# A change to a kernel

A Trainium2 kernel in Tile for eight cores. Each change is traced through the code before it is run; then its result is given, and at the end why.

## The inputs

From the reference program:

~~~python
kernel_name = 'mk_prb_d1_jaxref_r8_7a434a'
_drawn_inputs = setup_float32
def setup_float32(seed: int=0):
    np.random.seed(seed)
    _w = jnp.asarray
    def _L0_attn_setup():
        import jax, jax.numpy as jnp
        import numpy as np
        B, N, D = (8, 128, 512)
        H = 8
        HEAD_DIM = D // H
        E = HEAD_DIM // H
        key = jax.random.key(0)
        ks = jax.random.split(key, 7)
        s = 0.02
        return {'x': jax.random.normal(ks[0], (B, N, D), dtype=jnp.float32), 'Wqk_w': jax.random.normal(ks[1], (2 * HEAD_DIM, D), dtype=jnp.float32) * s, 'Wqk_b': jnp.zeros((2 * HEAD_DIM,), dtype=jnp.float32), 'Wv_w': jax.random.normal(ks[2], (HEAD_DIM, D), dtype=jnp.float32) * s, 'Wv_b': jnp.zeros((HEAD_DIM,), dtype=jnp.float32), 'Wo_w': jax.random.normal(ks[3], (D, HEAD_DIM), dtype=jnp.float32) * s, 'Wo_b': jnp.zeros((D,), dtype=jnp.float32)}
    _L0_attn_in = _L0_attn_setup()
    def _L0_ffn_setup():
        import jax, jax.numpy as jnp
        import numpy as np
        TOP_K = 2
        key = jax.random.key(0)
        k0, k1, k2 = jax.random.split(key, 3)
        B, S, D, H, E = (4, 256, 512, 512, 8)
        sc = 1.0 / np.sqrt(D).astype(np.float32)
        x = jax.random.normal(k0, (B, S, D), dtype=jnp.float32)
        W_gate = jax.random.normal(k1, (D, E), dtype=jnp.float32) * sc
        b_gate = jnp.zeros((E,), dtype=jnp.float32)
        W_e = jax.random.normal(k2, (E, D, H), dtype=jnp.float32) * sc
        b_e = jnp.zeros((E, H), dtype=jnp.float32)
        return {'x': x, 'W_gate': W_gate, 'b_gate': b_gate, 'W_e': W_e, 'b_e': b_e}
    _L0_ffn_in = _L0_ffn_setup()
    _d = {'L0_attn_x': _L0_attn_in['x'], 'L0_attn_Wqk_w': _L0_attn_in['Wqk_w'], 'L0_attn_Wqk_b': _L0_attn_in['Wqk_b'], 'L0_attn_Wv_w': _L0_attn_in['Wv_w'], 'L0_attn_Wv_b': _L0_attn_in['Wv_b'], 'L0_attn_Wo_w': _L0_attn_in['Wo_w'], 'L0_attn_Wo_b': _L0_attn_in['Wo_b'], 'L0_ffn_W_gate': _L0_ffn_in['W_gate'], 'L0_ffn_b_gate': _L0_ffn_in['b_gate'], 'L0_ffn_W_e': _L0_ffn_in['W_e'], 'L0_ffn_b_e': _L0_ffn_in['b_e']}
    _x0 = _d['L0_attn_x']
    _d['L0_attn_x'] = jax.random.normal(jax.random.fold_in(jax.random.key(0), 1), (4, 512, 512), dtype=_x0.dtype)
    del _x0
    return _d
def setup_float32(seed=0):
    import zlib
    import numpy as np
    out = dict(_drawn_inputs(seed))
    spreads = {'L0_attn_Wqk_b': (0.0, 0.8),
     'L0_attn_Wv_b': (0.0, 0.8),
     'L0_attn_Wo_b': (0.0, 0.1),
     'L0_ffn_b_gate': (0.0, 0.1),
     'L0_ffn_b_e': (0.0, 0.1)}
    factors = {'L0_attn_Wqk_w': 8.0, 'L0_attn_Wv_w': 8.0, 'L0_attn_Wo_w': 8.0}
    for name, (base, spread) in spreads.items():
        noise = np.random.default_rng([zlib.crc32(name.encode()), seed]).standard_normal(out[name].shape)
        drawn = base * np.exp(spread * noise) if base else spread * noise
        out[name] = jnp.asarray(drawn.astype(out[name].dtype))
    for name, factor in factors.items():
        out[name] = (out[name] * factor).astype(out[name].dtype)
    return out
def setup_inputs():
    return {k: jnp.asarray(v).astype(jnp.bfloat16) for k, v in setup_float32(0).items()}
~~~

## The kernel

This version passes the check below.

~~~python
import concourse.bass as bass
from contextlib import ExitStack
from concourse import mybir
from concourse.libnrt import (
    PhysicalAddress,
    get_dma_mask_from_physical,
    logical_to_physical_core_id,
)
from concourse.masks import make_identity
BF = mybir.dt.bfloat16
F32 = mybir.dt.float32
ALU = mybir.AluOpType
ACT = mybir.ActivationFunctionType
AX = mybir.AxisListType
BIG = 1.0e30
A_EX = (1, 3, 5, 7)
D_EX = (0, 2, 4, 6)
PARTS = ((0, 0, 512), (1, 0, 256), (1, 256, 512))
def input_shard_spec():
    return {"L0_attn_x": (("core_a", "core_b"), None, None)}
def kernel(tc, ins, outs):
    nc = tc.nc
    x = ins["L0_attn_x"]
    out = outs[0]
    b_e = ins["L0_ffn_b_e"]
    own = nc.sync.snap(nc.sync.partition_id() % 2)
    with ExitStack() as st:
        cp = st.enter_context(tc.tile_pool(name="const", bufs=1))
        wk = st.enter_context(tc.tile_pool(name="work", bufs=4))
        ps = st.enter_context(tc.tile_pool(name="ps", bufs=2, space=bass.MemoryType.PSUM))
        def zt(name, shape=(128, 512), dt=F32):
            return ps.tile(list(shape), dt, name=name, tag="z")
        def mt(name, shape=(128, 512), dt=F32):
            return ps.tile(list(shape), dt, name=name, tag="m")
        X = cp.tile([128, 4, 512], BF, name="X")
        WqkN = cp.tile([128, 512], BF, name="WqkN")
        WvN = cp.tile([64, 512], BF, name="WvN")
        WoN = cp.tile([128, 4, 64], BF, name="WoN")
        Wall = cp.tile([128, 4, 200], BF, name="Wall")
        WoA = cp.tile([128, 512], BF, name="WoA")
        Bbf = cp.tile([128, 200], BF, name="Bbf")
        Bbc = cp.tile([128, 200], F32, name="Bbc")
        NB = cp.tile([128, 4, 512], BF, name="NB")
        R = cp.tile([128, 4, 512], BF, name="R")
        We = [cp.tile([128, 4, 512], BF, name=f"We{e}") for e in range(8)]
        ones = cp.tile([128, 512], BF, name="ones")
        nc.vector.memset(ones[:], 1.0)
        ident = cp.tile([128, 128], BF, name="ident")
        make_identity(nc, ident[:])
        def load_we(e):
            nc.sync.dma_start(out=We[e][:], in_=ins["L0_ffn_W_e"][e].rearrange("(c p) h -> p c h", p=128))
        nc.scalar.dma_start(out=WqkN[:], in_=ins["L0_attn_Wqk_w"][:, :])
        nc.sync.dma_start(
            out=X[:, 0:2, :],
            in_=x[0, bass.ds(own * 256, 256), :].rearrange("(t p) d -> p t d", p=128),
        )
        nc.sync.dma_start(
            out=X[:, 2:4, :],
            in_=x[0, bass.ds(256 - own * 256, 256), :].rearrange("(t p) d -> p t d", p=128),
        )
        nc.scalar.dma_start(out=WvN[:], in_=ins["L0_attn_Wv_w"][:, :])
        nc.scalar.dma_start(
            out=Wall[:, :, 192:200],
            in_=ins["L0_ffn_W_gate"][:, :].rearrange("(c p) e -> p c e", p=128),
        )
        nc.scalar.dma_start(
            out=Bbf[:, 0:128], in_=ins["L0_attn_Wqk_b"][None, :].to_broadcast([128, 128])
        )
        nc.scalar.dma_start(
            out=Bbf[:, 128:192], in_=ins["L0_attn_Wv_b"][None, :].to_broadcast([128, 64])
        )
        nc.scalar.dma_start(
            out=Bbf[:, 192:200], in_=ins["L0_ffn_b_gate"][None, :].to_broadcast([128, 8])
        )
        nc.vector.memset(R[:], 0.0)
        nc.gpsimd.affine_select(
            out=R[:], in_=R[:], pattern=[[-2, 4], [0, 512]], base=-65, channel_multiplier=1,
            compare_op=ALU.not_equal, fill=-BIG,
        )
        QK = cp.tile([128, 4, 2, 8, 32], BF, name="QK")
        nc.vector.memset(QK[:], 0.0)
        nc.vector.memset(QK[:, :, 1, :, 24:25], 1.0)
        NG = cp.tile([128, 2, 128], BF, name="NG")
        nc.vector.memset(NG[:], 0.0)
        nc.vector.memset(NG[:, :, 72:73], 0.5)
        nc.vector.memset(WoA[:], 0.0)
        OG = cp.tile([128, 2, 128], BF, name="OG")
        nc.vector.memset(OG[:], 0.0)
        for e in D_EX:
            nc.vector.memset(OG[:, :, 64 + e:65 + e], 0.5)
        nc.vector.memset(OG[:, :, 72:73], 1.0)
        V = cp.tile([128, 4, 8, 9], BF, name="V")
        nc.vector.memset(V[:], 8.0)
        mhalf = cp.tile([128, 2], F32, name="mhalf")
        nc.gpsimd.memset(mhalf[:], -0.5)
        every = []
        for t, lo, hi in PARTS:
            ev = cp.tile([128, 8, hi - lo], BF, name=f"every{len(every)}")
            nc.gpsimd.memset(ev[:].rearrange("p r d -> p (r d)").bitcast(F32), 0.0)
            every.append(ev)
        nc.sync.dma_start(
            out=R[72:73, :, :], in_=b_e.rearrange("(a q) h -> q a h", q=2)[1:2, :, :]
        )
        load_we(1)
        nc.sync.dma_start(
            out=WoN[:], in_=ins["L0_attn_Wo_w"][:, :].rearrange("(c p) j -> p c j", p=128)
        )
        load_we(3)
        nc.sync.dma_start(out=WoA[64:72, :], in_=b_e[:, :])
        nc.sync.dma_start(out=WoA[72:73, :], in_=ins["L0_attn_Wo_b"][None, :])
        load_we(5)
        load_we(7)
        nc.sync.dma_start(
            out=NB[:],
            in_=b_e.rearrange("(a q) h -> q a h", q=2)[0:1, :, :].to_broadcast([128, 4, 512]),
        )
        for e in D_EX:
            load_we(e)
        cc = st.enter_context(
            tc.collective(
                replica_groups=[list(range(8))], shared_outs=[ev[:] for ev in every], sems=len(PARTS)
            )
        )
        pw = zt("pw")
        for _ in range(8):
            nc.tensor.matmul(pw[:], lhsT=ones[:, 0:128], rhs=ones[:], start=True, stop=True)
        pq = mt("pq", (128, 4, 128), BF)
        for c in range(4):
            nc.tensor.transpose(pq[:, c, :], WqkN[:, c * 128:(c + 1) * 128], ident[:])
        for j in range(2):
            nc.vector.tensor_copy(
                Wall[:, :, j * 64:(j + 1) * 64],
                pq[:].rearrange("p c (a q) -> p c q a", q=2)[:, :, j, :],
            )
        pv = mt("pv", (128, 4, 64), BF)
        for c in range(4):
            nc.tensor.transpose(pv[:, c, :], WvN[:, c * 128:(c + 1) * 128], ident[0:64, 0:64])
        nc.vector.tensor_copy(Wall[:, :, 128:192], pv[:])
        nc.gpsimd.tensor_copy(
            Bbc[:, 0:128].rearrange("p (q a) -> p q a", q=2),
            Bbf[:, 0:128].rearrange("p (a q) -> p q a", q=2),
        )
        nc.gpsimd.tensor_copy(Bbc[:, 128:200], Bbf[:, 128:200])
        pS = mt("pS", (128, 200))
        for c in range(4):
            nc.tensor.matmul(pS[:], lhsT=ones[:, 0:128], rhs=Wall[:, c, :], start=c == 0, stop=c == 3)
        S = cp.tile([128, 200], F32, name="S")
        nc.scalar.copy(S[:], pS[:])
        xT = cp.tile([128, 4, 4, 128], BF, name="xT")
        xnT = cp.tile([128, 2, 4, 128], BF, name="xnT")
        mv = cp.tile([128, 4, 2], F32, name="mv")
        ve = cp.tile([128, 4], F32, name="ve")
        rs = cp.tile([128, 4], F32, name="rs")
        nm = cp.tile([128, 4], F32, name="nm")
        F = cp.tile([128, 4, 200], F32, name="F")
        sel = cp.tile([128, 2, 8], F32, name="sel")
        NST = cp.tile([128, 2, 128], BF, name="NST")
        KT = cp.tile([128, 2, 512], BF, name="KT")
        QT = cp.tile([128, 2, 256], BF, name="QT")
        QM = cp.tile([128, 2, 2, 128], BF, name="QM")
        for tp in range(2):
            tt = slice(2 * tp, 2 * tp + 2)
            for t in (2 * tp, 2 * tp + 1):
                pt = zt("pt", (128, 4, 128), BF)
                for c in range(4):
                    nc.tensor.transpose(pt[:, c, :], X[:, t, c * 128:(c + 1) * 128], ident[:])
                nc.scalar.copy(xT[:, t], pt[:])
                bs = wk.tile([128, 6], F32, name="bs")
                nc.vector.bn_stats(bs[:], X[:, t, :])
                nc.vector.bn_aggr(mv[:, t, :], bs[:])
            nc.vector.tensor_scalar(ve[:, tt], mv[:, tt, 1], 1e-5, None, op0=ALU.add)
            nc.gpsimd.tensor_tensor(rs[:, tt], ve[:, tt], mhalf[:], op=ALU.pow)
            nc.vector.tensor_scalar(nm[:, tt], mv[:, tt, 0], -1.0, None, op0=ALU.mult)
            pU = mt("pU", (128, 2, 200))
            for i in range(2):
                t = 2 * tp + i
                for c in range(4):
                    nc.tensor.matmul(
                        pU[:, i, :], lhsT=xT[:, t, c, :], rhs=Wall[:, c, :], start=c == 0, stop=c == 3
                    )
            for i in range(2):
                t = 2 * tp + i
                A = wk.tile([128, 200], F32, name="A")
                nc.vector.scalar_tensor_tensor(
                    A[:], S[:], nm[:, t:t + 1], pU[:, i, :], op0=ALU.mult, op1=ALU.add
                )
                nc.vector.scalar_tensor_tensor(
                    F[:, t, :], A[:], rs[:, t:t + 1], Bbc[:], op0=ALU.mult, op1=ALU.add
                )
            Fk = F[:, tt, 64:128].rearrange("p t (h e) -> p t h e", e=8)
            nc.scalar.copy(QK[:, tt, 1, :, 0:8], Fk)
            nc.vector.tensor_tensor(QK[:, tt, 1, :, 16:24], Fk, QK[:, tt, 1, :, 0:8], op=ALU.subtract)
            nc.gpsimd.tensor_copy(QK[:, tt, 1, :, 8:16], Fk)
            if tp == 0:
                Fq = F[:, tt, 0:64].rearrange("p t (h e) -> p t h e", e=8)
                nc.scalar.copy(QK[:, tt, 0, :, 0:8], Fq)
                nc.vector.tensor_tensor(QK[:, tt, 0, :, 8:16], Fq, QK[:, tt, 0, :, 0:8], op=ALU.subtract)
                nc.gpsimd.tensor_copy(QK[:, tt, 0, :, 16:24], Fq)
            nc.gpsimd.tensor_copy(V[:, tt, :, 0:8], F[:, tt, 128:192].rearrange("p t (h e) -> p t h e", e=8))
        def flip(dst, src, ts, g):
            p = mt("pf", (128, len(ts), 128), BF)
            for i, t in enumerate(ts):
                nc.tensor.transpose(
                    p[:, i, :], QK[:, t, src, 4 * g:4 * g + 4, :].rearrange("p h r -> p (h r)"), ident[:]
                )
            nc.scalar.copy(dst, p[:].rearrange("p t k -> p (t k)"))
        for g in range(2):
            flip(QT[:, g, :], 0, (0, 1), g)
            flip(KT[:, g, :], 1, (0, 1, 2, 3), g)
        P = cp.tile([128, 2, 8, 4, 128], BF, name="P")
        OT = cp.tile([128, 2, 128], BF, name="OT")
        def scores(t):
            for g in range(2):
                for hp in range(2):
                    sc = ps.tile([128, 2, 512], F32, name="sc")
                    for i in range(2):
                        b = 32 * (2 * hp + i)
                        nc.tensor.matmul(
                            sc[:, i, :], lhsT=QT[b:b + 32, g, t * 128:(t + 1) * 128],
                            rhs=KT[b:b + 32, g, :], start=True, stop=True, tile_position=(b, 0),
                        )
                    h = 4 * g + 2 * hp
                    nc.vector.tensor_reduce(
                        QK[:, t, 0, h:h + 2, 24:25].rearrange("p h o -> p (h o)"), sc[:],
                        axis=AX.X, op=ALU.max, negate=True,
                    )
            p = mt("pf", (128, 2, 128), BF)
            for g in range(2):
                nc.tensor.transpose(
                    p[:, g, :], QK[:, t, 0, 4 * g:4 * g + 4, :].rearrange("p h r -> p (h r)"), ident[:]
                )
            nc.scalar.copy(QM[:, t], p[:])
        def probs(t):
            for g in range(2):
                for hp in range(2):
                    sc = ps.tile([128, 2, 4, 128], F32, name="sc")
                    for kt in range(4):
                        for i in range(2):
                            b = 32 * (2 * hp + i)
                            nc.tensor.matmul(
                                sc[:, i, kt, :], lhsT=KT[b:b + 32, g, kt * 128:(kt + 1) * 128],
                                rhs=QM[b:b + 32, t, g, :], start=True, stop=True, tile_position=(b, 0),
                            )
                    h = 4 * g + 2 * hp
                    nc.scalar.activation(
                        P[:, t, h:h + 2].rearrange("p i k q -> p i (k q)"),
                        sc[:].rearrange("p i k q -> p i (k q)"), ACT.Exp,
                    )
            pO = mt("pO", (128, 8, 9))
            for h in range(8):
                for kt in range(4):
                    nc.tensor.matmul(
                        pO[:, h, :], lhsT=P[:, t, h, kt, :], rhs=V[:, kt, h, :], start=kt == 0, stop=kt == 3
                    )
            rc = wk.tile([128, 8, 1], F32, name="rc")
            nc.vector.reciprocal(rc[:], pO[:, :, 8:9])
            nc.vector.tensor_tensor(
                OG[:, t, 0:64].rearrange("p (h e) -> p h e", e=8), pO[:, :, 0:8],
                rc[:].to_broadcast([128, 8, 8]), op=ALU.mult,
            )
            pg = mt("pg", (128, 128), BF)
            nc.tensor.transpose(pg[:], OG[:, t, :], ident[:])
            nc.vector.tensor_copy(OT[:, t, :], pg[:])
        scores(0)
        scores(1)
        for t in range(2):
            xn = wk.tile([128, 512], BF, name="xn")
            nc.vector.tensor_scalar(
                xn[:], X[:, t, :], mv[:, t, 0:1], rs[:, t:t + 1], op0=ALU.subtract, op1=ALU.mult
            )
            pn = zt("pn", (128, 4, 128), BF)
            for c in range(4):
                nc.tensor.transpose(pn[:, c, :], xn[:, c * 128:(c + 1) * 128], ident[:])
            nc.scalar.mul(xnT[:, t], pn[:], 0.5)
            mx = wk.tile([128, 8], F32, name="mx")
            nc.vector.max(out=mx[:], in_=F[:, t, 192:200])
            nc.vector.tensor_scalar(
                NG[:, t, 64:72], F[:, t, 192:200], mx[:, 1:2], None, op0=ALU.is_lt
            )
            nc.vector.tensor_scalar(
                sel[:, t, :], F[:, t, 192:200], mx[:, 1:2], -BIG, op0=ALU.is_lt, op1=ALU.mult
            )
            pn2 = mt("pn2", (128, 128), BF)
            nc.tensor.transpose(pn2[:], NG[:, t, :], ident[:])
            nc.scalar.copy(NST[:, t, :], pn2[:])
        nc.vector.tensor_scalar(NB[:], NB[:], -0.5, None, op0=ALU.mult)
        po = mt("po", (64, 4, 128), BF)
        for c in range(4):
            nc.tensor.transpose(po[:, c, :], WoN[:, c, :], ident[:])
        nc.scalar.copy(WoA[0:64, :], po[:].rearrange("p c d -> p (c d)"))
        probs(0)
        probs(1)
        rows = out[:, :, :].rearrange("b n d -> (b n) d").rearrange("(r t p) d -> t p r d", t=2, p=128)
        for k, (t, lo, hi) in enumerate(PARTS):
            n = hi - lo
            order = (1, 3, 5, 7, 0, 2, 4, 6) if t == 0 else (0, 1, 2, 3, 4, 5, 7, 6)
            acc = wk.tile([128, n], F32, name="acc", tag=f"acc{n}", bufs=2)
            rel = []
            for e in order:
                z = zt("z", (128, n))
                a = e in A_EX
                for c in range(4):
                    nc.tensor.matmul(
                        z[:], lhsT=xnT[:, t, c, :], rhs=We[e][:, c, lo:hi],
                        start=c == 0, stop=c == 3 and not a,
                    )
                r = wk.tile([128, n], BF, name="r", tag=f"r{n}", bufs=6)
                if a:
                    nc.tensor.matmul(
                        z[:], lhsT=NST[:, t, :], rhs=R[:, e // 2, lo:hi], start=False, stop=True
                    )
                    nc.scalar.activation(r[:], z[:], ACT.Relu)
                else:
                    nc.vector.scalar_tensor_tensor(
                        r[:], z[:], sel[:, t, e:e + 1], NB[:, e // 2, lo:hi], op0=ALU.add, op1=ALU.max
                    )
                rel.append(r)
            nc.gpsimd.tensor_tensor(acc[:], X[:, t, lo:hi], rel[0][:], op=ALU.add)
            for r in rel[1:6]:
                nc.gpsimd.tensor_tensor(acc[:], acc[:], r[:], op=ALU.add)
            y = mt("y", (128, n))
            nc.tensor.matmul(y[:], lhsT=OT[:, t, :], rhs=WoA[:, lo:hi], start=True, stop=False)
            for i, r in enumerate(rel[6:]):
                nc.tensor.matmul(y[:], lhsT=ident[:], rhs=r[:], start=False, stop=i == 1)
            Y = cp.tile([128, n], BF, name=f"Y{k}")
            nc.vector.tensor_tensor(Y[:], y[:], acc[:], op=ALU.add)
            for arm in tc.SwitchCoreId([mybir.EngineType.Pool]):
                rank = arm.logical % 8
                base = arm.logical - rank
                phys = [
                    logical_to_physical_core_id(base + r, arm.node_id_4, trn_type="TRN2")
                    for r in range(8)
                ]
                if rank == 0:
                    cnt = sum(
                        bin(get_dma_mask_from_physical(phys[r], phys[0])).count("1") for r in range(1, 8)
                    )
                    if k == 0:
                        cc.wait_entry_barrier(synchronizes=[ev[:] for ev in every])
                    cc.wait_inc(cc.sems[k], cnt, acquire=[every[k][:]])
                else:
                    pa = PhysicalAddress.from_phys(phys[0], node_id=arm.node_id_4)
                    cc.remote_dma(
                        every[k][:, rank, :], Y[:], remote_sem=cc.sems[k], pid=pa.pnc,
                        routing_id=pa.rid, dma_engine_mask=get_dma_mask_from_physical(phys[rank], phys[0]),
                    )
            nc.sync.dma_start(out=rows[t][:, 0, lo:hi], in_=Y[:])
            nc.sync.dma_start(out=rows[t][:, 1:8, lo:hi], in_=every[k][:, 1:8, :])
~~~

## The check

Each version is built for the chip and then run in the instruction-level simulator with its race detector on. The run must end, and the outputs must be finite and agree with the reference within bounds. A version can fail by a data race, a semaphore race, a deadlock, NaN or inf, wrong values, a read of memory that it has not written, or a refusal by the build. The simulator fills memory that was never written with NaN and refuses most reads of bytes that still belong to an earlier tile. Tile gives a tile its slot at its first write; tiles of one tag take their slots in the order in which the code first writes them, while other ready work may be reordered; a deadlock over slots is found when the kernel is built.

## Change 1, to the kernel above

~~~diff
--- before.py
+++ after.py
@@ -13,13 +13,14 @@
 ACT = mybir.ActivationFunctionType
 AX = mybir.AxisListType
 BIG = 1.0e30
-A_EX = (1, 3, 5, 7)
-D_EX = (0, 2, 4, 6)
+A_EX = (1, 3, 5)
+D_EX = (7, 0, 2, 4, 6)
 PARTS = ((0, 0, 512), (1, 0, 256), (1, 256, 512))
 def input_shard_spec():
     return {"L0_attn_x": (("core_a", "core_b"), None, None)}
 def kernel(tc, ins, outs):
     nc = tc.nc
+    E = mybir.EngineType
     x = ins["L0_attn_x"]
     out = outs[0]
     b_e = ins["L0_ffn_b_e"]
@@ -32,6 +33,8 @@
             return ps.tile(list(shape), dt, name=name, tag="z")
         def mt(name, shape=(128, 512), dt=F32):
             return ps.tile(list(shape), dt, name=name, tag="m")
+        def sct(name, shape=(128, 2, 512)):
+            return ps.tile(list(shape), F32, name=name, tag="sc")
         X = cp.tile([128, 4, 512], BF, name="X")
         WqkN = cp.tile([128, 512], BF, name="WqkN")
         WvN = cp.tile([64, 512], BF, name="WvN")
@@ -40,8 +43,8 @@
         WoA = cp.tile([128, 512], BF, name="WoA")
         Bbf = cp.tile([128, 200], BF, name="Bbf")
         Bbc = cp.tile([128, 200], F32, name="Bbc")
-        NB = cp.tile([128, 4, 512], BF, name="NB")
-        R = cp.tile([128, 4, 512], BF, name="R")
+        NB = cp.tile([128, 5, 512], BF, name="NB")
+        R = cp.tile([128, 3, 512], BF, name="R")
         We = [cp.tile([128, 4, 512], BF, name=f"We{e}") for e in range(8)]
         ones = cp.tile([128, 512], BF, name="ones")
         nc.vector.memset(ones[:], 1.0)
@@ -63,23 +66,20 @@
             out=Wall[:, :, 192:200],
             in_=ins["L0_ffn_W_gate"][:, :].rearrange("(c p) e -> p c e", p=128),
         )
-        nc.scalar.dma_start(
+        nc.sync.dma_start(
             out=Bbf[:, 0:128], in_=ins["L0_attn_Wqk_b"][None, :].to_broadcast([128, 128])
         )
-        nc.scalar.dma_start(
+        load_we(1)
+        nc.sync.dma_start(
             out=Bbf[:, 128:192], in_=ins["L0_attn_Wv_b"][None, :].to_broadcast([128, 64])
         )
-        nc.scalar.dma_start(
+        nc.sync.dma_start(
             out=Bbf[:, 192:200], in_=ins["L0_ffn_b_gate"][None, :].to_broadcast([128, 8])
-        )
-        nc.vector.memset(R[:], 0.0)
-        nc.gpsimd.affine_select(
-            out=R[:], in_=R[:], pattern=[[-2, 4], [0, 512]], base=-65, channel_multiplier=1,
-            compare_op=ALU.not_equal, fill=-BIG,
         )
         QK = cp.tile([128, 4, 2, 8, 32], BF, name="QK")
         nc.vector.memset(QK[:], 0.0)
         nc.vector.memset(QK[:, :, 1, :, 24:25], 1.0)
+        nc.vector.memset(R[:], 0.0)
         NG = cp.tile([128, 2, 128], BF, name="NG")
         nc.vector.memset(NG[:], 0.0)
         nc.vector.memset(NG[:, :, 72:73], 0.5)
@@ -98,54 +98,49 @@
             ev = cp.tile([128, 8, hi - lo], BF, name=f"every{len(every)}")
             nc.gpsimd.memset(ev[:].rearrange("p r d -> p (r d)").bitcast(F32), 0.0)
             every.append(ev)
-        nc.sync.dma_start(
-            out=R[72:73, :, :], in_=b_e.rearrange("(a q) h -> q a h", q=2)[1:2, :, :]
-        )
-        load_we(1)
-        nc.sync.dma_start(
-            out=WoN[:], in_=ins["L0_attn_Wo_w"][:, :].rearrange("(c p) j -> p c j", p=128)
-        )
-        load_we(3)
-        nc.sync.dma_start(out=WoA[64:72, :], in_=b_e[:, :])
-        nc.sync.dma_start(out=WoA[72:73, :], in_=ins["L0_attn_Wo_b"][None, :])
-        load_we(5)
-        load_we(7)
-        nc.sync.dma_start(
-            out=NB[:],
-            in_=b_e.rearrange("(a q) h -> q a h", q=2)[0:1, :, :].to_broadcast([128, 4, 512]),
-        )
-        for e in D_EX:
-            load_we(e)
         cc = st.enter_context(
             tc.collective(
                 replica_groups=[list(range(8))], shared_outs=[ev[:] for ev in every], sems=len(PARTS)
             )
         )
-        pw = zt("pw")
-        for _ in range(8):
-            nc.tensor.matmul(pw[:], lhsT=ones[:, 0:128], rhs=ones[:], start=True, stop=True)
+        st.enter_context(tc.manual_schedule(engines={E.PE, E.Activation, E.DVE, E.Pool}))
+        load_we(3)
+        load_we(5)
+        nc.sync.dma_start(
+            out=NB[:, 0, :], in_=b_e[7:8, :].to_broadcast([128, 512]),
+        )
+        nc.sync.dma_start(
+            out=NB[:, 1:5, :],
+            in_=b_e.rearrange("(a q) h -> q a h", q=2)[0:1, :, :].to_broadcast([128, 4, 512]),
+        )
+        nc.sync.dma_start(
+            out=WoN[:], in_=ins["L0_attn_Wo_w"][:, :].rearrange("(c p) j -> p c j", p=128)
+        )
+        load_we(7)
+        nc.sync.dma_start(out=WoA[64:72, :], in_=b_e[:, :])
+        nc.sync.dma_start(out=WoA[72:73, :], in_=ins["L0_attn_Wo_b"][None, :])
+        for e in D_EX[1:]:
+            load_we(e)
+        def warm(n):
+            pw = zt("pw")
+            for _ in range(n):
+                nc.tensor.matmul(pw[:], lhsT=ones[:, 0:128], rhs=ones[:], start=True, stop=True)
+        junk = cp.tile([128, 1], F32, name="junk")
+        nc.scalar.activation(junk[:], ones[:, 0:1], ACT.Exp)
+        warm(4)
         pq = mt("pq", (128, 4, 128), BF)
         for c in range(4):
             nc.tensor.transpose(pq[:, c, :], WqkN[:, c * 128:(c + 1) * 128], ident[:])
         for j in range(2):
-            nc.vector.tensor_copy(
+            nc.scalar.copy(
                 Wall[:, :, j * 64:(j + 1) * 64],
                 pq[:].rearrange("p c (a q) -> p c q a", q=2)[:, :, j, :],
             )
         pv = mt("pv", (128, 4, 64), BF)
         for c in range(4):
             nc.tensor.transpose(pv[:, c, :], WvN[:, c * 128:(c + 1) * 128], ident[0:64, 0:64])
-        nc.vector.tensor_copy(Wall[:, :, 128:192], pv[:])
-        nc.gpsimd.tensor_copy(
-            Bbc[:, 0:128].rearrange("p (q a) -> p q a", q=2),
-            Bbf[:, 0:128].rearrange("p (a q) -> p q a", q=2),
-        )
-        nc.gpsimd.tensor_copy(Bbc[:, 128:200], Bbf[:, 128:200])
-        pS = mt("pS", (128, 200))
-        for c in range(4):
-            nc.tensor.matmul(pS[:], lhsT=ones[:, 0:128], rhs=Wall[:, c, :], start=c == 0, stop=c == 3)
-        S = cp.tile([128, 200], F32, name="S")
-        nc.scalar.copy(S[:], pS[:])
+        nc.scalar.copy(Wall[:, :, 128:192], pv[:])
+        warm(3)
         xT = cp.tile([128, 4, 4, 128], BF, name="xT")
         xnT = cp.tile([128, 2, 4, 128], BF, name="xnT")
         mv = cp.tile([128, 4, 2], F32, name="mv")
@@ -153,178 +148,181 @@
         rs = cp.tile([128, 4], F32, name="rs")
         nm = cp.tile([128, 4], F32, name="nm")
         F = cp.tile([128, 4, 200], F32, name="F")
+        S = cp.tile([128, 200], F32, name="S")
         sel = cp.tile([128, 2, 8], F32, name="sel")
         NST = cp.tile([128, 2, 128], BF, name="NST")
         KT = cp.tile([128, 2, 512], BF, name="KT")
         QT = cp.tile([128, 2, 256], BF, name="QT")
         QM = cp.tile([128, 2, 2, 128], BF, name="QM")
-        for tp in range(2):
+        def tx(t):
+            pt = zt("pt", (128, 4, 128), BF)
+            for c in range(4):
+                nc.tensor.transpose(pt[:, c, :], X[:, t, c * 128:(c + 1) * 128], ident[:])
+            nc.scalar.copy(xT[:, t], pt[:])
+        def stats(t):
+            bs = wk.tile([128, 6], F32, name="bs")
+            nc.vector.bn_stats(bs[:], X[:, t, :])
+            return bs
+        def aggr(tp, bss):
             tt = slice(2 * tp, 2 * tp + 2)
-            for t in (2 * tp, 2 * tp + 1):
-                pt = zt("pt", (128, 4, 128), BF)
-                for c in range(4):
-                    nc.tensor.transpose(pt[:, c, :], X[:, t, c * 128:(c + 1) * 128], ident[:])
-                nc.scalar.copy(xT[:, t], pt[:])
-                bs = wk.tile([128, 6], F32, name="bs")
-                nc.vector.bn_stats(bs[:], X[:, t, :])
-                nc.vector.bn_aggr(mv[:, t, :], bs[:])
+            for i in range(2):
+                nc.vector.bn_aggr(mv[:, 2 * tp + i, :], bss[i][:])
             nc.vector.tensor_scalar(ve[:, tt], mv[:, tt, 1], 1e-5, None, op0=ALU.add)
+            nc.vector.tensor_scalar(nm[:, tt], mv[:, tt, 0], -1.0, None, op0=ALU.mult)
             nc.gpsimd.tensor_tensor(rs[:, tt], ve[:, tt], mhalf[:], op=ALU.pow)
-            nc.vector.tensor_scalar(nm[:, tt], mv[:, tt, 0], -1.0, None, op0=ALU.mult)
-            pU = mt("pU", (128, 2, 200))
-            for i in range(2):
-                t = 2 * tp + i
-                for c in range(4):
-                    nc.tensor.matmul(
-                        pU[:, i, :], lhsT=xT[:, t, c, :], rhs=Wall[:, c, :], start=c == 0, stop=c == 3
+        def umm(pU, t):
+            for c in range(4):
+                nc.tensor.matmul(
+                    pU[:, t % 2, :], lhsT=xT[:, t, c, :], rhs=Wall[:, c, :], start=c == 0, stop=c == 3
+                )
+        def center(pU, t):
+            A = wk.tile([128, 200], F32, name="A")
+            nc.vector.scalar_tensor_tensor(
+                A[:], S[:], nm[:, t:t + 1], pU[:, t % 2, :], op0=ALU.mult, op1=ALU.add
+            )
+            return A
+        def norm(eng, A, t):
+            eng.scalar_tensor_tensor(
+                F[:, t, :], A[:], rs[:, t:t + 1], Bbc[:], op0=ALU.mult, op1=ALU.add
+            )
+        def dup(t, j):
+            f = F[:, t, 64 * j:64 * j + 64].rearrange("p (h e) -> p h e", e=8)
+            rows = QK[:, t, j].rearrange("p h (s b e) -> p h s b e", b=2, e=8)
+            dst = rows[:, :, 0, :, :] if j else QK[:, t, 0].rearrange("p h (b r) -> p h b r", b=2)[:, :, :, 0:8]
+            nc.scalar.copy(dst, f[:, :, None, :].to_broadcast([128, 8, 2, 8]))
+        def low(eng, t, j):
+            f = F[:, t, 64 * j:64 * j + 64].rearrange("p (h e) -> p h e", e=8)
+            lo = 16 if j else 8
+            eng.tensor_tensor(QK[:, t, j, :, lo:lo + 8], f, QK[:, t, j, :, 0:8], op=ALU.subtract)
+        def vals(t):
+            nc.gpsimd.tensor_copy(V[:, t, :, 0:8], F[:, t, 128:192].rearrange("p (h e) -> p h e", e=8))
+        def normx(t):
+            xn = wk.tile([128, 512], BF, name="xn")
+            nc.vector.tensor_scalar(
+                xn[:], X[:, t, :], mv[:, t, 0:1], rs[:, t:t + 1], op0=ALU.subtract, op1=ALU.mult
+            )
+            return xn
+        def txn(xn, t):
+            pn = zt("pn", (128, 4, 128), BF)
+            for c in range(4):
+                nc.tensor.transpose(pn[:, c, :], xn[:, c * 128:(c + 1) * 128], ident[:])
+            nc.scalar.mul(xnT[:, t], pn[:], 0.5)
+        def gate(t):
+            mx = wk.tile([128, 8], F32, name="mx")
+            nc.vector.max(out=mx[:], in_=F[:, t, 192:200])
+            nc.vector.tensor_scalar(
+                NG[:, t, 64:72], F[:, t, 192:200], mx[:, 1:2], None, op0=ALU.is_lt
+            )
+            nc.vector.tensor_scalar(
+                sel[:, t, :], F[:, t, 192:200], mx[:, 1:2], -BIG, op0=ALU.is_lt, op1=ALU.mult
+            )
+        def flip(dst, src, ts):
+            p = mt("pf", (128, 2, 2, 128), BF)
+            for g in range(2):
+                for i, t in enumerate(ts):
+                    nc.tensor.transpose(
+                        p[:, g, i, :], QK[:, t, src, 4 * g:4 * g + 4, :].rearrange("p h r -> p (h r)"),
+                        ident[:],
                     )
-            for i in range(2):
-                t = 2 * tp + i
-                A = wk.tile([128, 200], F32, name="A")
-                nc.vector.scalar_tensor_tensor(
-                    A[:], S[:], nm[:, t:t + 1], pU[:, i, :], op0=ALU.mult, op1=ALU.add
+            nc.scalar.copy(dst, p[:].rearrange("p g t k -> p g (t k)"))
+        rel = {}
+        def moe(z, e, t, cs=range(4), lo=0, hi=512, last=False):
+            for c in cs:
+                nc.tensor.matmul(
+                    z, lhsT=xnT[:, t, c, :], rhs=We[e][:, c, lo:hi], start=c == 0, stop=last and c == 3
                 )
-                nc.vector.scalar_tensor_tensor(
-                    F[:, t, :], A[:], rs[:, t:t + 1], Bbc[:], op0=ALU.mult, op1=ALU.add
-                )
-            Fk = F[:, tt, 64:128].rearrange("p t (h e) -> p t h e", e=8)
-            nc.scalar.copy(QK[:, tt, 1, :, 0:8], Fk)
-            nc.vector.tensor_tensor(QK[:, tt, 1, :, 16:24], Fk, QK[:, tt, 1, :, 0:8], op=ALU.subtract)
-            nc.gpsimd.tensor_copy(QK[:, tt, 1, :, 8:16], Fk)
-            if tp == 0:
-                Fq = F[:, tt, 0:64].rearrange("p t (h e) -> p t h e", e=8)
-                nc.scalar.copy(QK[:, tt, 0, :, 0:8], Fq)
-                nc.vector.tensor_tensor(QK[:, tt, 0, :, 8:16], Fq, QK[:, tt, 0, :, 0:8], op=ALU.subtract)
-                nc.gpsimd.tensor_copy(QK[:, tt, 0, :, 16:24], Fq)
-            nc.gpsimd.tensor_copy(V[:, tt, :, 0:8], F[:, tt, 128:192].rearrange("p t (h e) -> p t h e", e=8))
-        def flip(dst, src, ts, g):
-            p = mt("pf", (128, len(ts), 128), BF)
-            for i, t in enumerate(ts):
-                nc.tensor.transpose(
-                    p[:, i, :], QK[:, t, src, 4 * g:4 * g + 4, :].rearrange("p h r -> p (h r)"), ident[:]
-                )
-            nc.scalar.copy(dst, p[:].rearrange("p t k -> p (t k)"))
-        for g in range(2):
-            flip(QT[:, g, :], 0, (0, 1), g)
-            flip(KT[:, g, :], 1, (0, 1, 2, 3), g)
+        def mask(z, e, t):
+            nc.tensor.matmul(z, lhsT=NST[:, t, :], rhs=R[:, e // 2, :], start=False, stop=True)
+        def relu(z, e, t):
+            r = wk.tile([128, 512], BF, name="r", bufs=10)
+            nc.scalar.activation(r[:], z, ACT.Relu)
+            rel[e, t] = r
+        def dexp(e, t, lo=0, hi=512):
+            z = zt("zd", (128, hi - lo))
+            moe(z[:], e, t, lo=lo, hi=hi, last=True)
+            r = wk.tile([128, 512], BF, name="r", bufs=10)
+            nc.vector.scalar_tensor_tensor(
+                r[:, 0:hi - lo], z[:], sel[:, t, e:e + 1], NB[:, D_EX.index(e), lo:hi],
+                op0=ALU.add, op1=ALU.max,
+            )
+            rel[e, t] = r
+        acc = [cp.tile([128, 512], F32, name=f"acc{t}") for t in range(2)]
+        def add(e, t, first=False):
+            nc.gpsimd.tensor_tensor(
+                acc[t][:], X[:, t, :] if first else acc[t][:], rel[e, t][:], op=ALU.add
+            )
         P = cp.tile([128, 2, 8, 4, 128], BF, name="P")
         OT = cp.tile([128, 2, 128], BF, name="OT")
-        def scores(t):
-            for g in range(2):
-                for hp in range(2):
-                    sc = ps.tile([128, 2, 512], F32, name="sc")
-                    for i in range(2):
-                        b = 32 * (2 * hp + i)
-                        nc.tensor.matmul(
-                            sc[:, i, :], lhsT=QT[b:b + 32, g, t * 128:(t + 1) * 128],
-                            rhs=KT[b:b + 32, g, :], start=True, stop=True, tile_position=(b, 0),
-                        )
-                    h = 4 * g + 2 * hp
-                    nc.vector.tensor_reduce(
-                        QK[:, t, 0, h:h + 2, 24:25].rearrange("p h o -> p (h o)"), sc[:],
-                        axis=AX.X, op=ALU.max, negate=True,
-                    )
-            p = mt("pf", (128, 2, 128), BF)
+        pO = {}
+        def p1(t, g, hp):
+            sc = sct("sc")
+            for i in range(2):
+                b = 32 * (2 * hp + i)
+                nc.tensor.matmul(
+                    sc[:, i, :], lhsT=QT[b:b + 32, g, t * 128:(t + 1) * 128],
+                    rhs=KT[b:b + 32, g, :], start=True, stop=True, tile_position=(b, 0),
+                )
+            h = 4 * g + 2 * hp
+            nc.vector.tensor_reduce(
+                QK[:, t, 0, h:h + 2, 24:25].rearrange("p h o -> p (h o)"), sc[:],
+                axis=AX.X, op=ALU.max, negate=True,
+            )
+        def qm(t):
+            p = mt("pm", (128, 2, 128), BF)
             for g in range(2):
                 nc.tensor.transpose(
                     p[:, g, :], QK[:, t, 0, 4 * g:4 * g + 4, :].rearrange("p h r -> p (h r)"), ident[:]
                 )
             nc.scalar.copy(QM[:, t], p[:])
-        def probs(t):
-            for g in range(2):
-                for hp in range(2):
-                    sc = ps.tile([128, 2, 4, 128], F32, name="sc")
-                    for kt in range(4):
-                        for i in range(2):
-                            b = 32 * (2 * hp + i)
-                            nc.tensor.matmul(
-                                sc[:, i, kt, :], lhsT=KT[b:b + 32, g, kt * 128:(kt + 1) * 128],
-                                rhs=QM[b:b + 32, t, g, :], start=True, stop=True, tile_position=(b, 0),
-                            )
-                    h = 4 * g + 2 * hp
-                    nc.scalar.activation(
-                        P[:, t, h:h + 2].rearrange("p i k q -> p i (k q)"),
-                        sc[:].rearrange("p i k q -> p i (k q)"), ACT.Exp,
+        def p2(t, g, hp):
+            sc = sct("sc2", (128, 2, 4, 128))
+            for kt in range(4):
+                for i in range(2):
+                    b = 32 * (2 * hp + i)
+                    nc.tensor.matmul(
+                        sc[:, i, kt, :], lhsT=KT[b:b + 32, g, kt * 128:(kt + 1) * 128],
+                        rhs=QM[b:b + 32, t, g, :], start=True, stop=True, tile_position=(b, 0),
                     )
-            pO = mt("pO", (128, 8, 9))
-            for h in range(8):
+            h = 4 * g + 2 * hp
+            nc.scalar.activation(
+                P[:, t, h:h + 2].rearrange("p i k q -> p i (k q)"),
+                sc[:].rearrange("p i k q -> p i (k q)"), ACT.Exp,
+            )
+        def av(t, g, hp):
+            if g == 0 and hp == 0:
+                pO[t] = mt("pO", (128, 8, 9))
+            for h in (4 * g + 2 * hp, 4 * g + 2 * hp + 1):
                 for kt in range(4):
                     nc.tensor.matmul(
-                        pO[:, h, :], lhsT=P[:, t, h, kt, :], rhs=V[:, kt, h, :], start=kt == 0, stop=kt == 3
+                        pO[t][:, h, :], lhsT=P[:, t, h, kt, :], rhs=V[:, kt, h, :],
+                        start=kt == 0, stop=kt == 3,
                     )
+        def fin(t):
             rc = wk.tile([128, 8, 1], F32, name="rc")
-            nc.vector.reciprocal(rc[:], pO[:, :, 8:9])
+            nc.vector.reciprocal(rc[:], pO[t][:, :, 8:9])
             nc.vector.tensor_tensor(
-                OG[:, t, 0:64].rearrange("p (h e) -> p h e", e=8), pO[:, :, 0:8],
+                OG[:, t, 0:64].rearrange("p (h e) -> p h e", e=8), pO[t][:, :, 0:8],
                 rc[:].to_broadcast([128, 8, 8]), op=ALU.mult,
             )
+        def tog(t):
             pg = mt("pg", (128, 128), BF)
             nc.tensor.transpose(pg[:], OG[:, t, :], ident[:])
-            nc.vector.tensor_copy(OT[:, t, :], pg[:])
-        scores(0)
-        scores(1)
-        for t in range(2):
-            xn = wk.tile([128, 512], BF, name="xn")
-            nc.vector.tensor_scalar(
-                xn[:], X[:, t, :], mv[:, t, 0:1], rs[:, t:t + 1], op0=ALU.subtract, op1=ALU.mult
-            )
-            pn = zt("pn", (128, 4, 128), BF)
-            for c in range(4):
-                nc.tensor.transpose(pn[:, c, :], xn[:, c * 128:(c + 1) * 128], ident[:])
-            nc.scalar.mul(xnT[:, t], pn[:], 0.5)
-            mx = wk.tile([128, 8], F32, name="mx")
-            nc.vector.max(out=mx[:], in_=F[:, t, 192:200])
-            nc.vector.tensor_scalar(
-                NG[:, t, 64:72], F[:, t, 192:200], mx[:, 1:2], None, op0=ALU.is_lt
-            )
-            nc.vector.tensor_scalar(
-                sel[:, t, :], F[:, t, 192:200], mx[:, 1:2], -BIG, op0=ALU.is_lt, op1=ALU.mult
-            )
-            pn2 = mt("pn2", (128, 128), BF)
-            nc.tensor.transpose(pn2[:], NG[:, t, :], ident[:])
-            nc.scalar.copy(NST[:, t, :], pn2[:])
-        nc.vector.tensor_scalar(NB[:], NB[:], -0.5, None, op0=ALU.mult)
-        po = mt("po", (64, 4, 128), BF)
-        for c in range(4):
-            nc.tensor.transpose(po[:, c, :], WoN[:, c, :], ident[:])
-        nc.scalar.copy(WoA[0:64, :], po[:].rearrange("p c d -> p (c d)"))
-        probs(0)
-        probs(1)
+            nc.scalar.copy(OT[:, t, :], pg[:])
         rows = out[:, :, :].rearrange("b n d -> (b n) d").rearrange("(r t p) d -> t p r d", t=2, p=128)
-        for k, (t, lo, hi) in enumerate(PARTS):
-            n = hi - lo
-            order = (1, 3, 5, 7, 0, 2, 4, 6) if t == 0 else (0, 1, 2, 3, 4, 5, 7, 6)
-            acc = wk.tile([128, n], F32, name="acc", tag=f"acc{n}", bufs=2)
-            rel = []
-            for e in order:
-                z = zt("z", (128, n))
-                a = e in A_EX
-                for c in range(4):
-                    nc.tensor.matmul(
-                        z[:], lhsT=xnT[:, t, c, :], rhs=We[e][:, c, lo:hi],
-                        start=c == 0, stop=c == 3 and not a,
-                    )
-                r = wk.tile([128, n], BF, name="r", tag=f"r{n}", bufs=6)
-                if a:
-                    nc.tensor.matmul(
-                        z[:], lhsT=NST[:, t, :], rhs=R[:, e // 2, lo:hi], start=False, stop=True
-                    )
-                    nc.scalar.activation(r[:], z[:], ACT.Relu)
-                else:
-                    nc.vector.scalar_tensor_tensor(
-                        r[:], z[:], sel[:, t, e:e + 1], NB[:, e // 2, lo:hi], op0=ALU.add, op1=ALU.max
-                    )
-                rel.append(r)
-            nc.gpsimd.tensor_tensor(acc[:], X[:, t, lo:hi], rel[0][:], op=ALU.add)
-            for r in rel[1:6]:
-                nc.gpsimd.tensor_tensor(acc[:], acc[:], r[:], op=ALU.add)
-            y = mt("y", (128, n))
+        Y = {}
+        def total(k, es):
+            t, lo, hi = PARTS[k]
+            y = mt("y", (128, hi - lo))
             nc.tensor.matmul(y[:], lhsT=OT[:, t, :], rhs=WoA[:, lo:hi], start=True, stop=False)
-            for i, r in enumerate(rel[6:]):
-                nc.tensor.matmul(y[:], lhsT=ident[:], rhs=r[:], start=False, stop=i == 1)
-            Y = cp.tile([128, n], BF, name=f"Y{k}")
-            nc.vector.tensor_tensor(Y[:], y[:], acc[:], op=ALU.add)
-            for arm in tc.SwitchCoreId([mybir.EngineType.Pool]):
+            for i, e in enumerate(es):
+                nc.tensor.matmul(
+                    y[:], lhsT=ident[:], rhs=rel[e, t][:, 0:hi - lo], start=False, stop=i == len(es) - 1
+                )
+            Y[k] = cp.tile([128, hi - lo], BF, name=f"Y{k}")
+            nc.vector.tensor_tensor(Y[k][:], y[:], acc[t][:, lo:hi], op=ALU.add)
+        def send(k):
+            t, lo, hi = PARTS[k]
+            for arm in tc.SwitchCoreId([E.Pool]):
                 rank = arm.logical % 8
                 base = arm.logical - rank
                 phys = [
@@ -341,8 +339,153 @@
                 else:
                     pa = PhysicalAddress.from_phys(phys[0], node_id=arm.node_id_4)
                     cc.remote_dma(
-                        every[k][:, rank, :], Y[:], remote_sem=cc.sems[k], pid=pa.pnc,
+                        every[k][:, rank, :], Y[k][:], remote_sem=cc.sems[k], pid=pa.pnc,
                         routing_id=pa.rid, dma_engine_mask=get_dma_mask_from_physical(phys[rank], phys[0]),
                     )
-            nc.sync.dma_start(out=rows[t][:, 0, lo:hi], in_=Y[:])
+            nc.sync.dma_start(out=rows[t][:, 0, lo:hi], in_=Y[k][:])
             nc.sync.dma_start(out=rows[t][:, 1:8, lo:hi], in_=every[k][:, 1:8, :])
+        V_, G_ = nc.vector, nc.gpsimd
+        tx(0)
+        b0 = stats(0)
+        tx(1)
+        b1 = stats(1)
+        aggr(0, (b0, b1))
+        pS = mt("pS", (128, 200))
+        for c in range(4):
+            nc.tensor.matmul(pS[:], lhsT=ones[:, 0:128], rhs=Wall[:, c, :], start=c == 0, stop=c == 3)
+        nc.scalar.copy(S[:], pS[:])
+        G_.tensor_copy(
+            Bbc[:, 0:128].rearrange("p (q a) -> p q a", q=2),
+            Bbf[:, 0:128].rearrange("p (a q) -> p q a", q=2),
+        )
+        G_.tensor_copy(Bbc[:, 128:200], Bbf[:, 128:200])
+        pU0 = mt("pU0", (128, 2, 200))
+        umm(pU0, 0)
+        tx(2)
+        umm(pU0, 1)
+        tx(3)
+        b2 = stats(2)
+        xn0 = normx(0)
+        b3 = stats(3)
+        aggr(1, (b2, b3))
+        G_.affine_select(
+            out=R[:], in_=R[:], pattern=[[-2, 3], [0, 512]], base=-65, channel_multiplier=1,
+            compare_op=ALU.not_equal, fill=-BIG,
+        )
+        nc.sync.dma_start(
+            out=R[72:73, :, :], in_=b_e.rearrange("(a q) h -> q a h", q=2)[1:2, 0:3, :]
+        )
+        txn(xn0, 0)
+        A0 = center(pU0, 0)
+        norm(V_, A0, 0)
+        dup(0, 1)
+        A1 = center(pU0, 1)
+        norm(G_, A1, 1)
+        pU1 = mt("pU1", (128, 2, 200))
+        umm(pU1, 2)
+        umm(pU1, 3)
+        z1 = sct("z1")
+        moe(z1[:, 0, :], 1, 0)
+        xn1 = normx(1)
+        txn(xn1, 1)
+        dup(0, 0)
+        low(V_, 0, 1)
+        low(V_, 0, 0)
+        dup(1, 1)
+        dup(1, 0)
+        low(G_, 1, 0)
+        low(G_, 1, 1)
+        A2 = center(pU1, 2)
+        norm(V_, A2, 2)
+        dup(2, 1)
+        A3 = center(pU1, 3)
+        norm(G_, A3, 3)
+        dup(3, 1)
+        low(V_, 2, 1)
+        low(G_, 3, 1)
+        moe(z1[:, 1, :], 1, 1)
+        flip(QT[:], 0, (0, 1))
+        flip(KT[:, :, 0:256], 1, (0, 1))
+        gate(0)
+        gate(1)
+        z3 = sct("z3")
+        moe(z3[:, 0, :], 3, 0)
+        pn2 = mt("pn2", (128, 2, 128), BF)
+        for t in range(2):
+            nc.tensor.transpose(pn2[:, t, :], NG[:, t, :], ident[:])
+        nc.scalar.copy(NST[:], pn2[:])
+        flip(KT[:, :, 256:512], 1, (2, 3))
+        for t in range(4):
+            vals(t)
+        mask(z1[:, 0, :], 1, 0)
+        mask(z1[:, 1, :], 1, 1)
+        relu(z1[:, 0, :], 1, 0)
+        relu(z1[:, 1, :], 1, 1)
+        moe(z3[:, 1, :], 3, 1)
+        p1(0, 0, 0)
+        mask(z3[:, 0, :], 3, 0)
+        mask(z3[:, 1, :], 3, 1)
+        relu(z3[:, 0, :], 3, 0)
+        relu(z3[:, 1, :], 3, 1)
+        add(1, 0, True)
+        add(1, 1, True)
+        def aexp(e, t, mid=None):
+            z = zt("za")
+            moe(z[:], e, t, cs=(0, 1))
+            if mid:
+                mid()
+            moe(z[:], e, t, cs=(2, 3))
+            mask(z[:], e, t)
+            relu(z[:], e, t)
+        aexp(5, 0, lambda: p1(0, 0, 1))
+        aexp(5, 1, lambda: p1(0, 1, 0))
+        add(3, 0)
+        add(3, 1)
+        V_.tensor_scalar(NB[:], NB[:], -0.5, None, op0=ALU.mult)
+        p1(0, 1, 1)
+        dexp(7, 0)
+        add(5, 0)
+        po = mt("po", (64, 4, 128), BF)
+        for c in range(4):
+            nc.tensor.transpose(po[:, c, :], WoN[:, c, :], ident[:])
+        nc.scalar.copy(WoA[0:64, :], po[:].rearrange("p c d -> p (c d)"))
+        dexp(7, 1)
+        add(5, 1)
+        qm(0)
+        steps = [(0, 0), (0, 1), (1, 0), (1, 1)]
+        fill = [(0, 0), (0, 1), (2, 0), (2, 1)]
+        for i, (g, hp) in enumerate(steps):
+            p1(1, g, hp)
+            p2(0, g, hp)
+            if i:
+                av(0, *steps[i - 1])
+            dexp(*fill[i])
+            add(*((7, 0), (7, 1), (0, 0), (0, 1))[i])
+        qm(1)
+        av(0, 1, 1)
+        fin(0)
+        dexp(4, 0)
+        add(2, 0)
+        p2(1, 0, 0)
+        tog(0)
+        p2(1, 0, 1)
+        av(1, 0, 0)
+        dexp(6, 0)
+        add(2, 1)
+        p2(1, 1, 0)
+        av(1, 0, 1)
+        total(0, (4, 6))
+        p2(1, 1, 1)
+        av(1, 1, 0)
+        send(0)
+        dexp(4, 1, 0, 256)
+        av(1, 1, 1)
+        fin(1)
+        dexp(6, 1, 0, 256)
+        tog(1)
+        total(1, (4, 6))
+        dexp(4, 1, 256, 512)
+        dexp(6, 1, 256, 512)
+        send(1)
+        total(2, (4, 6))
+        send(2)
~~~

### Trace

1. Hunks in order.
 - `A_EX`/`D_EX`: expert 7 moves from the ScalarE form to the VectorE form. `E` alias; `sct` gives tag `sc` (two banks per slot).
 - `NB` becomes [128,5,512] and `R` [128,3,512].
 - Bias loads into `Bbf` move to the sync queue; the affine_select on `R` moves later.
 - Weight loads are reordered, `cc` is entered earlier, and `manual_schedule` is entered for PE, Activation, DVE and Pool.
 - `warm`, `junk`; the `Wall` copies move to ScalarE; `Bbc` and `S` move later.
 - The body becomes helpers; `r` gets 10 buffers of 512; `acc` becomes two const tiles.
 - `send(k)` and a hand-written issue order are added.

2. PSUM space. Tag `z` is 2×1 bank, `m` 2×1, `sc` 2×2, so 2+2+4 = 8 banks. `z1` at [128,2,512] fp32 is 4 KiB, which fits one `sc` slot. `pf` at [128,2,2,128] BF is 1024 B and `pU0` is 1600 B, one bank each. It fits exactly.

3. Does moving expert 7 leave its bias or mask behind? `D_EX.index(7)` is 0, and `NB[:, 0, :]` is loaded from `b_e[7:8, :]`. Slots 1..4 receive experts 0, 2, 4, 6, matching index 1..4. The in-place `V_.tensor_scalar(NB[:], NB[:], -0.5, ...)` precedes the first `dexp(7, 0)`. The value max(z+sel, -0.5b) still owes +0.5b; the loop `for e in D_EX: nc.vector.memset(OG[:, :, 64 + e:65 + e], 0.5)` now includes 7 and pays it through `WoA[64:72]`. A masked expert gives -0.5b+0.5b = 0.

4. The `R` path. Pattern `[[-2, 3], ...]`, base -65: slots 0, 1, 2 get -BIG on partitions 65, 67, 69, the rows of experts 1, 3, 5. The DMA writes row 72 with `[1:2, 0:3, :]`, shape 1×3×512, issued in the code after the affine_select, so it is not overwritten. `NG[:, :, 72:73]` is 0.5. The memset of `R` is still earlier. All of it is written before the first `mask`.

5. `dup` by hand. For j=1, 32 splits into s=2, b=2, e=8; s=0 covers columns 0:8 and 8:16, and `low` writes 16:24. For j=0, b=2 and r=16 with `0:8` covers 0:8 and 16:24, and `low` writes 8:16. These are the old columns. Column 24 stays from the memsets. The source `f[:, :, None, :]` broadcasts to [128,8,2,8], equal to the destination shape, with three free dims, as the old `QK[:, tt, 1, :, 0:8]` copy had.

6. `flip` shapes: p is (g, t, k), rearranged to (g, t k); `QT[:]` is [128,2,256], and the `KT` halves cover 0:256 and 256:512. Calls for t 0,1 follow `low(G_, 1, 1)`; the call for t 2,3 follows `low(G_, 3, 1)`. The first score to write QK column 24 is later than the Q flip.

7. Can in-order engines block on slots? It suffices that the code's serial order always has a free slot when a tile is first written. Tag `m`: pq, pv, pS, pU0, pU1, pf, pf, pn2, pf, po, pm, pO0, pm, pg, pO1, y0, pg, y1, y2.
 - Early: `pS` is copied to `S` before `pU0` is written; pU1 comes after both `center(pU0, ...)` calls; the Q flip comes after `center(pU1, 3)`.
 - Middle: po and pm(0) hold both slots, and both are copied before `av(0, 0, 0)` writes pO0. pm(1) takes the other slot and is copied to `QM`.
 - Late: pO0 ends at `fin(0)`, then pg(0). pO1 takes the other slot. y0 needs pg(0)'s copy, earlier in the code. pg(1) follows y0's add, also earlier. y1 follows `fin(1)`, and y2 follows pg(1)'s copy. Never three live.

8. Tag `sc`: z1 and z3 fill both slots; `p1(0, 0, 0)` is the third. Both `relu(z1...)` precede it in the code, and their inputs, the masks, precede them, so the slot frees. `p1(0, 0, 1)` inside the first `aexp` comes after relu of z3. In the loop p1 and p2 alternate, each drained by a reduce or an Exp directly after it. Tag `z`: every pt, pn, za and zd is evacuated in the same helper; pw is unread and ends at its last matmul. No wait points forward.

9. Tag `r`, 10 slots: the first ten are (1,0) through (0,1). The eleventh, (2,0), needs (1,0), released by `add(1, 0, True)` long before. Later tiles reuse slots released by `add(1..5)`. `rel[4, 1]` is rebound by the second-half `dexp`, but `total(1, (4, 6))` traces before that, so it takes columns 0:256 of the first tile; `total(2)` takes the second. The unwritten columns 256:512 are never read.

10. Do the sums cover every expert? acc[0] takes X, 1, 3, 5, 7, 0, 2; acc[1] takes the same through the loop adds (7,0), (7,1), (0,0), (0,1), then `add(2, 0)` and `add(2, 1)`. `total` adds 4 and 6 by identity matmul. All eight appear once per t, and `add(2, 1)` precedes `send(0)`.

11. Accumulation groups. Split moe groups start at c==0 and end in `mask` with stop; `p1` between the halves of za writes other banks, so `first_mm` there does not clear za's bits. The Trainium skill's PSUM page gives the zero region as the written bank. `umm(pU0, 0)` and `umm(pU0, 1)` run one after the other. Groups in pO are closed per head before the next starts, so a later clear costs only bits.

12. Row tiles: in p1 and p2 the two row positions write `sc[:, i, ...]`, separate 2 KiB banks. The Trainium skill forbids two row tiles in one bank at once; that does not occur here.

13. Operands. Pool ops read `A`, `rs`, `ve`, `mhalf`, `Bbf`, `Bbc`, `R`, `F`, `QK`, `X`, `acc`, `r`, `Y`: all SBUF, no PSUM. `center` and `dexp` take one PSUM tensor each. Is `scalar_tensor_tensor` legal on Pool? The Trainium skill does not say; nothing printed refuses it, so it stays a small risk. All VectorE and Pool operands start at partition 0, so VectorE's different-quadrant hazard is absent.

14. Cross-core part. On rank 0, Pool stops in `send(0)` until the others arrive; after it Pool has only `send(1)` and `send(2)`. Other ranks' sends need their own Y and nothing that rank 0 does in or after `send(0)`. Semaphore k and count are unchanged, and the entry barrier is still under k == 0. The `every` memsets still precede `cc`. No circular wait is formed.

15. Space: r 10240 B and acc 4096 B replace 9216 and 6144; NB and R cancel. No growth.

16. Weighing: no fault was found. The riskiest new access is the reuse of an `sc` slot by `p1(0, 0, 0)` under fixed order, closed by `relu(z1[:, 1, :], 1, 1)` standing before it. What remains is builder acceptance of the Pool scalar_tensor_tensor and of `manual_schedule` around the core switch. The forecast is a pass.

Verdict before the run: it passes the check (chance of passing: 77 in 100).

### Result

The version was refused by the build.

~~~text
ValueError: I-300: Engine Pool is invalid for TensorScalarPtr instruction. Must be DVE. A scalar_tensor_tensor runs only on the Vector engine (DVE), and the compiler refuses the program. Use nc.vector.scalar_tensor_tensor
~~~

## Trying a fix

The build refuses a scalar_tensor_tensor placed on Pool: "Engine Pool is invalid for TensorScalarPtr instruction. Must be DVE". Step 13 named this instruction as a risk and let it stand. The helper `norm(eng, A, t)` issues `eng.scalar_tensor_tensor(...)`, and the hand-written order passes `G_`, that is `nc.gpsimd`, twice: `norm(G_, A1, 1)` and `norm(G_, A3, 3)`. The version before the change issued all four normalisations with `nc.vector`, so these two lines set the fault off. The message names no line; both calls have the same slip. A repair must put both on the Vector engine and keep their operands. Changing the engine argument does that without further tiles. The other Pool helper, `low(G_, ...)`, uses `tensor_tensor`, a form the passing kernel already ran on Pool, so it stays.

~~~diff
--- before.py
+++ after.py
@@ -381,5 +381,5 @@
         dup(0, 1)
         A1 = center(pU0, 1)
-        norm(G_, A1, 1)
+        norm(V_, A1, 1)
         pU1 = mt("pU1", (128, 2, 200))
         umm(pU1, 2)
@@ -400,5 +400,5 @@
         dup(2, 1)
         A3 = center(pU1, 3)
-        norm(G_, A3, 3)
+        norm(V_, A3, 3)
         dup(3, 1)
         low(V_, 2, 1)
~~~

With both calls on `V_`, all scalar_tensor_tensor instructions run on the Vector engine. The operands are unchanged, and `rs` and `Bbc` come from Pool instructions that stand earlier in the code, so the fixed orders gain no forward wait. Slots and space stay the same. The refusal came from the build, so a race or a scheduling fault behind it may still show; the recount of slots and values found none. A pass is likely. Chance of passing: 80 in 100.

The patched version passed the check.

The run confirms that no refusal remains behind the first one; the patched version was not run on a chip. The patch cures the fault and gives up Pool's share of the normalisation for t = 1 and t = 3. No run tested either hunk alone. "The other Pool helper, `low(G_, ...)`" is false: `add`, `vals` and `aggr` issue Pool work too. "A repair must put both on the Vector engine" is too strict: two `tensor_tensor` steps on Pool inside `norm`, with `rs` broadcast, would also avoid the refused instruction, though no run tried them.

## Why change 1 failed

A scalar_tensor_tensor belongs on the Vector engine alone; the rule comes from the build's message. Before the change these lines were protected because the kernel issued the instruction as `nc.vector.scalar_tensor_tensor` for all four values of t. The new `eng` parameter of `norm` took that fixed engine away.

On a chip. The build refuses this version, so no program exists and nothing reaches a chip.

The trace in hindsight. Step 13 asked the right question and let it go with "nothing printed refuses it, so it stays a small risk", taking the absence of a refusal for permission. The printed code held a warning: in the kernel before the change every `scalar_tensor_tensor` is on `nc.vector`, while Pool gets `tensor_tensor`, `tensor_copy`, `memset` and `affine_select`. Among the Pool instructions of the change, the two `norm(G_, ...)` calls alone were of a kind that the earlier kernel never ran on Pool, which deserved the top risk in step 16 in place of the `sc` slot reuse. The message was needed to make the refusal certain.

Step 14 has a false premise in "Pool stops in `send(0)` until the others arrive". `cc.wait_inc` as called here only declares that the semaphore will gain a count; it executes nothing and does not hold Pool. Rank 0's later reads and writes of `every[k]`, such as the store to `rows[t]`, wait for the count. This has no part in the refusal.

Step 9 is short in "Later tiles reuse slots released by `add(1..5)`". There are 18 `r` tiles over 10 slots, so eight slots must be reused. The adds of experts 1, 3 and 5 release only six; the last two tiles can take those of (7,0) and (7,1), which the adds of expert 7 release, also earlier in the code. Its conclusion holds, and so does the space count of step 15.

To carry over. When a change passes an engine as a parameter to a helper, list each instruction with each engine it is called on; a `scalar_tensor_tensor` must be on the Vector engine, and a `tensor_tensor` accepted on Pool does not vouch for it.
